# Which layer-norm reciprocal roots the Pool queue runs after the expert loop in a gated two-layer cross-attention kernel

A Trainium2 kernel in raw Bass, reviewed for correctness before it was run.

## The reference

~~~python
import numpy as np
import jax
import jax.numpy as jnp
def _softmax(x, axis=-1):
    return jax.nn.softmax(x, axis=axis)
def _gelu(x):
    return jax.nn.gelu(x, approximate=True)
def _silu(x):
    return jax.nn.silu(x)
def _sigmoid(x):
    return jax.nn.sigmoid(x)
def _layernorm(x, axis=-1, eps=1e-05):
    m = jnp.mean(x, axis=axis, keepdims=True)
    v = jnp.var(x, axis=axis, keepdims=True)
    return (x - m) / jnp.sqrt(v + eps)
def _scatter_add(tgt, idx, src, axis=0):
    return tgt.at[idx].add(src)
def _segment_sum(src, seg, n):
    return jax.ops.segment_sum(src, seg, n)
kernel_name = 'mk_flamingo_gated_d2_seqx_r8_4b49d9'
def setup_inputs(seed: int=0):
    np.random.seed(seed)
    _w = jnp.asarray
    def _rec_inputs():
        import jax
        import jax.numpy as jnp
        _rk = jax.random.key(seed)
        x = -0.0002928 + 1 * jax.random.normal(jax.random.fold_in(_rk, 1), (8, 128, 128), jnp.float32)
        _lenS = 128 - jax.random.randint(jax.random.fold_in(_rk, 7), (8,), 0, max(1, 128 // 4) + 1, jnp.int32)
        _lenS2 = 128 - jax.random.randint(jax.random.fold_in(_rk, 8), (8,), 0, max(1, 128 // 4) + 1, jnp.int32)
        _ctx_1024P = jax.random.normal(jax.random.fold_in(_rk, 11), (8, 16, 128), jnp.float32)
        _ctx_1024c = jax.random.dirichlet(jax.random.fold_in(_rk, 511), 0.3 * jnp.ones((16,), jnp.float32), (8, 128))
        _ctx_1024t = jnp.einsum('bsk,bkd->bsd', _ctx_1024c, _ctx_1024P)
        _ctx_1024t = _ctx_1024t * jax.lax.rsqrt(jnp.mean(jnp.square(_ctx_1024t)) + 1e-12) * 0.953939
        ctx_1024 = 4.13588e-05 + 0.999923 * (_ctx_1024t + 0.3 * jax.random.normal(jax.random.fold_in(_rk, 611), (8, 128, 128), jnp.float32))
        _g = jax.random.normal(jax.random.fold_in(_rk, 9001), (2, 2), jnp.float32)
        _g = jnp.sign(_g) * jnp.maximum(jnp.abs(_g), 1.0) + (_g == 0) * 1.0
        g_xattn = _g[0]
        g_ffn = _g[1]
        return (x, ctx_1024, g_xattn, g_ffn)
    x, ctx_1024, g_xattn, g_ffn = _rec_inputs()
    def _L0_xattn_setup():
        import jax, jax.numpy as jnp
        import numpy as np
        FEATURE_DIM = 128
        NUM_HEADS = 16
        HEAD_DIM = FEATURE_DIM // NUM_HEADS
        key = jax.random.key(seed)
        ks = jax.random.split(key, 11)
        B, SQ, SKV, D = (4, 128, 256, FEATURE_DIM)
        s = 1.0 / np.sqrt(D)
        return {'query': jax.random.normal(ks[0], (B, SQ, D), jnp.float32), 'key': jax.random.normal(ks[1], (B, SKV, D), jnp.float32), 'value': jax.random.normal(ks[2], (B, SKV, D), jnp.float32), 'wq': jax.random.normal(ks[3], (D, D), jnp.float32) * s, 'bq': jnp.zeros((D,), jnp.float32), 'wk': jax.random.normal(ks[4], (D, D), jnp.float32) * s, 'bk': jnp.zeros((D,), jnp.float32), 'wv': jax.random.normal(ks[5], (D, D), jnp.float32) * s, 'bv': jnp.zeros((D,), jnp.float32), 'wo': jax.random.normal(ks[6], (D, D), jnp.float32) * s, 'bo': jnp.zeros((D,), jnp.float32)}
    _L0_xattn_all = _L0_xattn_setup()
    _L0_xattn_in = {k: v for k, v in _L0_xattn_all.items() if k in ('wq', 'bq', 'wk', 'bk', 'wv', 'bv', 'wo', 'bo')}
    del _L0_xattn_all
    def _L0_ffn_setup():
        import jax, jax.numpy as jnp
        import numpy as np
        TOPK = 4
        N_GROUPS = 4
        TOPK_GROUPS = 2
        ROUTE_SCALE = 2.5
        def _gate(x2, Wg):
            T = x2.shape[0]
            E = Wg.shape[0]
            scores = x2 @ Wg.T
            s = jax.nn.sigmoid(scores)
            g = s.reshape(T, N_GROUPS, E // N_GROUPS)
            group_scores = g.max(axis=-1)
            _, gidx = jax.lax.top_k(group_scores, TOPK_GROUPS)
            group_mask = jnp.any(jax.nn.one_hot(gidx, N_GROUPS, dtype=jnp.bool_), axis=1)
            masked = jnp.where(group_mask[:, :, None], g, -jnp.inf).reshape(T, E)
            _, idx = jax.lax.top_k(masked, TOPK)
            w = jnp.take_along_axis(s, idx, axis=1)
            w = w / jnp.sum(w, axis=-1, keepdims=True)
            w = w * ROUTE_SCALE
            return (w.astype(x2.dtype), idx)
        key = jax.random.key(seed)
        ks = jax.random.split(key, 6)
        B, S, D, I, E = (2, 256, 128, 128, 16)
        scale = 0.02
        return {'x': jax.random.normal(ks[0], (B, S, D), dtype=jnp.float32), 'Wg': jax.random.normal(ks[1], (E, D), dtype=jnp.float32) * scale, 'W1': jax.random.normal(ks[2], (E, I, D), dtype=jnp.float32) * scale, 'b1': jnp.zeros((E, I), dtype=jnp.float32), 'W2': jax.random.normal(ks[3], (E, D, I), dtype=jnp.float32) * scale, 'b2': jnp.zeros((E, D), dtype=jnp.float32), 'W3': jax.random.normal(ks[4], (E, I, D), dtype=jnp.float32) * scale, 'b3': jnp.zeros((E, I), dtype=jnp.float32)}
    _L0_ffn_all = _L0_ffn_setup()
    _L0_ffn_in = {k: v for k, v in _L0_ffn_all.items() if k in ('Wg', 'W1', 'b1', 'W2', 'b2', 'W3', 'b3')}
    del _L0_ffn_all
    def _L1_xattn_setup():
        import jax, jax.numpy as jnp
        import numpy as np
        EMBED = 128
        B, I, J = (8, 256, 256)
        SCALE = EMBED ** (-0.5)
        key = jax.random.key(seed)
        ks = jax.random.split(key, 5)
        s = EMBED ** (-0.5)
        return {'q_in': jax.random.normal(ks[0], (B, I, EMBED), dtype=jnp.float32), 'k_v': jax.random.normal(ks[1], (B, J, EMBED), dtype=jnp.float32), 'Wq': jax.random.normal(ks[2], (EMBED, EMBED), dtype=jnp.float32) * s, 'bq': jnp.zeros((EMBED,), dtype=jnp.float32), 'Wk': jax.random.normal(ks[3], (EMBED, EMBED), dtype=jnp.float32) * s, 'bk': jnp.zeros((EMBED,), dtype=jnp.float32), 'Wv': jax.random.normal(ks[4], (EMBED, EMBED), dtype=jnp.float32) * s, 'bv': jnp.zeros((EMBED,), dtype=jnp.float32)}
    _L1_xattn_all = _L1_xattn_setup()
    _L1_xattn_in = {k: v for k, v in _L1_xattn_all.items() if k in ('Wq', 'bq', 'Wk', 'bk', 'Wv', 'bv')}
    del _L1_xattn_all
    def _L1_ffn_setup():
        import jax, jax.numpy as jnp
        import numpy as np
        D_MODEL = 128
        key = jax.random.key(seed)
        k_x, k_w, k_a1, k_a2 = jax.random.split(key, 4)
        x = jax.random.normal(k_x, (4, 256, D_MODEL), dtype=jnp.float32)
        weight = jax.random.normal(k_w, (D_MODEL, D_MODEL), dtype=jnp.float32) * 0.02
        aux_weight1 = jax.random.normal(k_a1, (D_MODEL, D_MODEL), dtype=jnp.float32) * 0.02
        aux_weight2 = jax.random.normal(k_a2, (D_MODEL, D_MODEL), dtype=jnp.float32) * 0.02
        bias = jnp.zeros((D_MODEL,), dtype=jnp.float32)
        return {'x': x, 'weight': weight, 'aux_weight1': aux_weight1, 'aux_weight2': aux_weight2, 'bias': bias}
    _L1_ffn_all = _L1_ffn_setup()
    _L1_ffn_in = {k: v for k, v in _L1_ffn_all.items() if k in ('weight', 'aux_weight1', 'aux_weight2', 'bias')}
    del _L1_ffn_all
    return {'x': x, 'ctx_1024': ctx_1024, 'g_xattn': g_xattn, 'g_ffn': g_ffn, 'L0_xattn_wq': _L0_xattn_in['wq'], 'L0_xattn_bq': _L0_xattn_in['bq'], 'L0_xattn_wk': _L0_xattn_in['wk'], 'L0_xattn_bk': _L0_xattn_in['bk'], 'L0_xattn_wv': _L0_xattn_in['wv'], 'L0_xattn_bv': _L0_xattn_in['bv'], 'L0_xattn_wo': _L0_xattn_in['wo'], 'L0_xattn_bo': _L0_xattn_in['bo'], 'L0_ffn_Wg': _L0_ffn_in['Wg'], 'L0_ffn_W1': _L0_ffn_in['W1'], 'L0_ffn_b1': _L0_ffn_in['b1'], 'L0_ffn_W2': _L0_ffn_in['W2'], 'L0_ffn_b2': _L0_ffn_in['b2'], 'L0_ffn_W3': _L0_ffn_in['W3'], 'L0_ffn_b3': _L0_ffn_in['b3'], 'L1_xattn_Wq': _L1_xattn_in['Wq'], 'L1_xattn_bq': _L1_xattn_in['bq'], 'L1_xattn_Wk': _L1_xattn_in['Wk'], 'L1_xattn_bk': _L1_xattn_in['bk'], 'L1_xattn_Wv': _L1_xattn_in['Wv'], 'L1_xattn_bv': _L1_xattn_in['bv'], 'L1_ffn_weight': _L1_ffn_in['weight'], 'L1_ffn_aux_weight1': _L1_ffn_in['aux_weight1'], 'L1_ffn_aux_weight2': _L1_ffn_in['aux_weight2'], 'L1_ffn_bias': _L1_ffn_in['bias']}
def reference(x, ctx_1024, g_xattn, g_ffn, L0_xattn_wq, L0_xattn_bq, L0_xattn_wk, L0_xattn_bk, L0_xattn_wv, L0_xattn_bv, L0_xattn_wo, L0_xattn_bo, L0_ffn_Wg, L0_ffn_W1, L0_ffn_b1, L0_ffn_W2, L0_ffn_b2, L0_ffn_W3, L0_ffn_b3, L1_xattn_Wq, L1_xattn_bq, L1_xattn_Wk, L1_xattn_bk, L1_xattn_Wv, L1_xattn_bv, L1_ffn_weight, L1_ffn_aux_weight1, L1_ffn_aux_weight2, L1_ffn_bias):
    import jax
    import jax.numpy as jnp
    def _L0_xattn_ref(query, key, value, wq, bq, wk, bk, wv, bv, wo, bo):
        import jax, jax.numpy as jnp
        import numpy as np
        FEATURE_DIM = 128
        NUM_HEADS = 16
        HEAD_DIM = FEATURE_DIM // NUM_HEADS
        B, SQ, D = query.shape
        H, HD = (NUM_HEADS, HEAD_DIM)
        q = (query @ wq.T + bq).reshape(B, SQ, H, HD).transpose(0, 2, 1, 3)
        k = (key @ wk.T + bk).reshape(B, -1, H, HD).transpose(0, 2, 1, 3)
        v = (value @ wv.T + bv).reshape(B, -1, H, HD).transpose(0, 2, 1, 3)
        scores = jnp.einsum('bhqd,bhkd->bhqk', q, k) / jnp.sqrt(jnp.asarray(HD, q.dtype))
        attn = jax.nn.softmax(scores, axis=-1)
        ctx = jnp.einsum('bhqk,bhkd->bhqd', attn, v)
        ctx = ctx.transpose(0, 2, 1, 3).reshape(B, SQ, D)
        return ctx @ wo.T + bo
    def _L0_ffn_ref(x, Wg, W1, b1, W2, b2, W3, b3):
        import jax, jax.numpy as jnp
        import numpy as np
        TOPK = 4
        N_GROUPS = 4
        TOPK_GROUPS = 2
        ROUTE_SCALE = 2.5
        def _gate(x2, Wg):
            T = x2.shape[0]
            E = Wg.shape[0]
            scores = x2 @ Wg.T
            s = jax.nn.sigmoid(scores)
            g = s.reshape(T, N_GROUPS, E // N_GROUPS)
            group_scores = g.max(axis=-1)
            _, gidx = jax.lax.top_k(group_scores, TOPK_GROUPS)
            group_mask = jnp.any(jax.nn.one_hot(gidx, N_GROUPS, dtype=jnp.bool_), axis=1)
            masked = jnp.where(group_mask[:, :, None], g, -jnp.inf).reshape(T, E)
            _, idx = jax.lax.top_k(masked, TOPK)
            w = jnp.take_along_axis(s, idx, axis=1)
            w = w / jnp.sum(w, axis=-1, keepdims=True)
            w = w * ROUTE_SCALE
            return (w.astype(x2.dtype), idx)
        shape = x.shape
        D = shape[-1]
        x2 = x.reshape(-1, D)
        weights, indices = _gate(x2, Wg)
        E = Wg.shape[0]
        y = jnp.zeros_like(x2)
        for e in range(E):
            we = jnp.sum(weights * (indices == e), axis=-1)
            h = jax.nn.silu(x2 @ W1[e].T + b1[e]) * (x2 @ W3[e].T + b3[e])
            y = y + (h @ W2[e].T + b2[e]) * we[:, None]
        return y.reshape(shape)
    def _L1_xattn_ref(q_in, k_v, Wq, bq, Wk, bk, Wv, bv):
        import jax, jax.numpy as jnp
        import numpy as np
        EMBED = 128
        B, I, J = (8, 256, 256)
        SCALE = EMBED ** (-0.5)
        q = q_in @ Wq + bq
        k = k_v @ Wk + bk
        v = k_v @ Wv + bv
        sim = jnp.einsum('bid,bjd->bij', q, k) * SCALE
        attn = jax.nn.softmax(sim, axis=-1)
        out = jnp.einsum('bij,bjd->bid', attn, v)
        return out
    def _L1_ffn_ref(x, weight, aux_weight1, aux_weight2, bias):
        import jax, jax.numpy as jnp
        import numpy as np
        D_MODEL = 128
        h = jnp.einsum('btc,cd->btd', x, weight)
        h = jnp.einsum('btc,cd->btd', h, aux_weight1)
        h = jnp.einsum('btc,cd->btd', h, aux_weight2)
        return jnp.tanh(h + bias)
    x = x + jnp.tanh(g_xattn[0]) * _L0_xattn_ref(_layernorm(x, axis=-1), ctx_1024, ctx_1024, L0_xattn_wq, L0_xattn_bq, L0_xattn_wk, L0_xattn_bk, L0_xattn_wv, L0_xattn_bv, L0_xattn_wo, L0_xattn_bo)
    x = x + jnp.tanh(g_ffn[0]) * _L0_ffn_ref(_layernorm(x, axis=-1), L0_ffn_Wg, L0_ffn_W1, L0_ffn_b1, L0_ffn_W2, L0_ffn_b2, L0_ffn_W3, L0_ffn_b3)
    x = x + jnp.tanh(g_xattn[1]) * _L1_xattn_ref(_layernorm(x, axis=-1), ctx_1024, L1_xattn_Wq, L1_xattn_bq, L1_xattn_Wk, L1_xattn_bk, L1_xattn_Wv, L1_xattn_bv)
    x = x + jnp.tanh(g_ffn[1]) * _L1_ffn_ref(_layernorm(x, axis=-1), L1_ffn_weight, L1_ffn_aux_weight1, L1_ffn_aux_weight2, L1_ffn_bias)
    return x
_drawn_inputs = setup_inputs
def setup_inputs(seed=0):
    import zlib
    import numpy as np
    out = dict(_drawn_inputs(seed))
    spreads = {'g_ffn': (-1.0, 0.6),
     'L0_xattn_bq': (0.0, 0.406),
     'L0_xattn_bk': (0.0, 2.0),
     'L0_xattn_bv': (0.0, 0.1),
     'L0_xattn_bo': (0.0, 0.1),
     'L0_ffn_b1': (0.0, 0.8),
     'L0_ffn_b2': (0.0, 0.387),
     'L0_ffn_b3': (0.0, 0.8),
     'L1_xattn_bq': (0.0, 1.844),
     'L1_xattn_bk': (0.0, 2.0),
     'L1_xattn_bv': (0.0, 0.404),
     'L1_ffn_bias': (0.0, 0.8)}
    factors = {'L0_ffn_W1': 8.0,
     'L0_ffn_W2': 8.0,
     'L0_ffn_W3': 8.0,
     'L1_ffn_weight': 7.528,
     'L1_ffn_aux_weight1': 7.318,
     'L1_ffn_aux_weight2': 7.412}
    for name, (base, spread) in spreads.items():
        noise = np.random.default_rng([zlib.crc32(name.encode()), seed]).standard_normal(out[name].shape)
        drawn = base * np.exp(spread * noise) if base else spread * noise
        out[name] = jnp.asarray(drawn.astype(out[name].dtype))
    for name, factor in factors.items():
        out[name] = (out[name] * factor).astype(out[name].dtype)
    return out
~~~

## The kernel before

This version failed with a data race:

~~~text
RaceCondition: Single-core race (core 0)
WRITE(var_eps) without proper synchronization with prior op READ(var_eps) which is Pool instruction #108, but this WRITE is only synchronized with Pool instructions through #106.
Prior Instruction I-521 :  PL TensorTensor wait:S[var_ready]>=5 out=[dt.float32@rstd_set:[[8, 128], [1, 4]]] in=[dt.float32@var_eps_set:[[8, 128], [1, 4]], dt.float32@minus_half_set:[[8, 128], [1, 4]]] op=AluOpType.pow  update:S[rstd_ready]++1
Current Instruction I-3083 : DVE TensorScalarPtr wait:S[vec]>=63 out=[dt.float32@var_eps_set:[[8, 128], [1, 4]]] in=[dt.float32@mv_set+1:[[16, 128], [2, 4]], 0.00001] op0=AluOpType.add reverse0=False op1=AluOpType.bypass reverse1=False apply_transpose=False is_tensor_scalar_addr=False is_scalar_tensor_tensor=False is_tensor_tensor_scan=False negate_second_output=False  update:S[var_ready]++1
~~~

Parts that the change does not touch are left out, as marked.

~~~python
import numpy as np
import concourse.bass as bass
from concourse import mybir
from contextlib import ExitStack
F32 = mybir.dt.float32
F32R = mybir.dt.float32r
BF16 = mybir.dt.bfloat16
F16 = mybir.dt.float16
U32 = mybir.dt.uint32
ALU = mybir.AluOpType
ACT = mybir.ActivationFunctionType
AX = mybir.AxisListType.X
P = 128
D = 128
B = 8
HALVES = 2
HB = B // HALVES
HT = HB * P
T = B * P
H = 16
HD = D // H
E = 16
G = 4
EG = E // G
EPS = 1e-5
ROUTE_SCALE = 2.5
BIG = 3.0e38
TAKEN = 3.3e38
A_WK, A_WQ, A_ID, A_COL = 0, D, 2 * D, 3 * D
A_W = 3 * D + 4
(W_V, W_O, W_Q1, W_K1, W_F, W_A1, W_A2, W_G, W_LOW) = (0, 256, 384, 512, 640, 768, 896, 1024, 1024 + E)
B_W = W_LOW + G * G
Q_PARTS = (0, 0, 0, 1, 1, 2)
K_PARTS = (0, 1, 2, 0, 1, 0)
MAX_ROW = HD * len(Q_PARTS)
TWO_ONES = 0x3F803F80
GROUPS = 4
GH = H // GROUPS
NG = B * GROUPS
ST_LAG = 9
AV_LAG = ST_LAG + 3
VC = 3 * HD + 1
RING = 4
SETS = (range(0, HB), range(HB, HB + 2), range(HB + 2, B))
STEPS = NG + AV_LAG + GROUPS
EARLY = 2
CHUNKS = ((0, 2), (2, 5), (5, 10), (10, 16))
STEP_EXP = 42
STEP_N2 = 32
HRING = 4
WEB = 4
AHEAD = 2
def flamingo(nc, x, ctx_t, w_a, w_b, rows, gates, b2, w_big, b_cols, out):
    scale0 = float(HD) ** -0.5
    scale1 = float(D) ** -0.5
    web_dram = nc.dram_tensor("web_dram", [E, T], F32, kind="Internal").ap()
    stack = ExitStack()
    with stack:
        def sb(name, shape, dt=F32):
            return stack.enter_context(nc.sbuf_tensor(name, shape, dt))
        def sem(name):
            return stack.enter_context(nc.semaphore(name))
# ... lines 63 to 66 left out
        def set_cols(k):
            return slice(0, len(SETS[k]) * P)
        def norm_range(norm, k):
            return seqs_range(k) if norm <= 2 else SETS[k]
        def flat(ap):
            return ap.rearrange("p b t -> p (b t)")
# ... lines 73 to 123 left out
        with ExitStack() as first:
            def once(name, shape, dt=F32):
                return first.enter_context(nc.sbuf_tensor(name, shape, dt))
# ... lines 127 to 138 left out
        y_t, q1_t, pr, pr_t, ff, fft, x4 = (ks_free[:, n * T:(n + 1) * T] for n in range(7))
        pr, pr_t, ff, fft, x4 = (t.rearrange("p (b t) -> p b t", b=B) for t in (pr, pr_t, ff, fft, x4))
        w_first = ctx_sb[:, 0:EARLY * 3 * D].rearrange("p (e w) -> p e w", e=EARLY)
        w_rest = ks_free[:, 0:(E - EARLY) * 3 * D].rearrange("p (e w) -> p e w", e=E - EARLY)
        negm1 = sb("negm1", [P, 2, B])
        den1 = sb("den1", [P, 2, B])
        ps = stack.enter_context(nc.psum_tensor("ps", [P, 8, 512], F32))
        ident = wa[:, A_ID:A_ID + P]
        x_in, ctx_in = ([sem(f"{n}_in{h}") for h in range(HALVES)] for n in ("x", "ctx"))
        wa_in, wb_in, row_in, gate_in, b2_in, bcol_in = (
            sem(n) for n in ("wa_in", "wb_in", "row_in", "gate_in", "b2_in", "bcol_in"))
        rows_in = [sem(f"rows_in{n}") for n in range(4)]
        negm_in = [sem(f"negm_in{n}") for n in range(2)]
        web_in = [sem(f"web_in{n}") for n in range(WEB)]
        raw_in = [sem(f"raw_in{n}") for n in range(len(CHUNKS))]
        wt_out = sem("wt_out")
        out_done = sem("out_done")
        vec = sem("vec")
        vec_u = sem("vec_u")
        pads, pools_ready = sem("pads"), sem("pools_ready")
        var_ready, rstd_ready, xn_ready, xn_tr, xn_t_ready = (
            sem(n) for n in ("var_ready", "rstd_ready", "xn_ready", "xn_tr", "xn_t_ready"))
        proj_ready, part1, rest_ready, part2, part3 = (
            sem(n) for n in ("proj_ready", "part1", "rest_ready", "part2", "part3"))
        v_proj, v_evac, v_part1, v_rest, v_part2, v_done = (
            sem(n) for n in ("v_proj", "v_evac", "v_part1", "v_rest", "v_part2", "v_done"))
        k1_proj, k1_evac, wf_mm, wf_evac, tg_ready, identb_ready, xb_ready, bcol_ready = (
            sem(n) for n in ("k1_proj", "k1_evac", "wf_mm", "wf_evac", "tg_ready", "identb_ready", "xb_ready",
                             "bcol_ready"))
        s_ready, max_done, negm_ready, t_ready, t_evac = (
            sem(n) for n in ("s_ready", "max_done", "negm_ready", "t_ready", "t_evac"))
        st_ready, exp_done, p2_pool, p2_vec, av_done = (
            sem(n) for n in ("st_ready", "exp_done", "p2_pool", "p2_vec", "av_done"))
        o_done, o_proj, x1_done = (sem(n) for n in ("o_done", "o_proj", "x1_done"))
        x_split, gate_mm, gate_evac, gate_exp, wts_ready, wts_tr, wt_evac, b2_ready, b2_mm, low_done = (
            sem(n) for n in ("x_split", "gate_mm", "gate_evac", "gate_exp", "wts_ready", "wts_tr", "wt_evac",
                             "b2_ready", "b2_mm", "low_done"))
        a_ready, c_ready, act_t, h0_done, mult_done, hi_done, w2_done = (
            sem(n) for n in ("a_ready", "c_ready", "act_t", "h0_done", "mult_done", "hi_done", "w2_done"))
        lo_done = [sem(f"lo_done{n}") for n in range(2)]
        w_hi, w13_lo, w2_lo = (sem(n) for n in ("w_hi", "w13_lo", "w2_lo"))
        y_evac, y_tr, q1_mm, q1_evac, s1_mm, negm1_done, p_done, p_tr, p_evac, av1_mm, f_mm, f_add, f_tanh, x4_done = (
            sem(n) for n in ("y_evac", "y_tr", "q1_mm", "q1_evac", "s1_mm", "negm1_done", "p_done", "p_tr", "p_evac",
                             "av1_mm", "f_mm", "f_add", "f_tanh", "x4_done"))
        def wait(eng, s, count):
            if not isinstance(count, int) or count > 0:
                eng.wait_ge(s, count)
        def tok(b):
            return slice(b * P, (b + 1) * P)
        def half(h):
            return slice(h * HT, (h + 1) * HT)
        def seqs(h):
            return slice(h * HB, (h + 1) * HB)
        def seqs_range(h):
            return range(h * HB, (h + 1) * HB)
        def w_of(e):
            if isinstance(e, int) and e < EARLY:
                return w_first[:, e:e + 1, :]
            return w_rest[:, bass.ds(e - EARLY, 1), :]
        def by_vec(j):
            return j % GROUPS == GROUPS - 1
        def wait_p2(eng, j):
            if j >= 0:
                if by_vec(j):
                    eng.wait_ge(p2_vec, j // GROUPS + 1)
                else:
                    eng.wait_ge(p2_pool, j - j // GROUPS + 1)
        def t_before_negm(b):
            return b + max(0, b - 3)
        def t_before_o(b):
            return min(B, b + 4) + b
        NORMS = [(1, 0), (1, 1), (2, 0), (2, 1), (3, 0), (4, 0), (3, 1), (3, 2), (4, 1), (4, 2)]
        def norm_count(norm, h):
            return NORMS.index((norm, h)) + 1
        def stage_bank(stage, k):
            n = ("experts", "norm 3", "queries", "scores", "probabilities", "values", "norm 4", "last").index(stage)
            return (6, 0, 2)[k] + n % 2
        def norm_bank(norm, h):
            return 4 + h if norm == 1 else (0, 6)[h] if norm == 2 else stage_bank(f"norm {norm}", h)
        def gate_bank(h):
            return (1, 7)[h]
        def wts_bank(h):
            return (0, 6)[h]
        block = stack.enter_context(nc.Block())
        @block.sync
        def _(sp):
            x_t = x.rearrange("b t d -> t b d")
            sp.dma_start(x0[:, seqs(0), :], x_t[:, seqs(0), :]).then_inc(x_in[0], 16)
            sp.dma_start(wa[:, :], w_a).then_inc(wa_in, 16)
            sp.dma_start(x0[:, seqs(1), :], x_t[:, seqs(1), :]).then_inc(x_in[1], 16)
            for h in range(HALVES):
                sp.dma_start(ctx_sb[:, half(h)], ctx_t[:, half(h)]).then_inc(ctx_in[h], 16)
            sp.dma_start(wb[:, :], w_b).then_inc(wb_in, 16)
            sp.dma_start(row_sb[:, :], rows.partition_broadcast(P)).then_inc(row_in, 16)
            sp.dma_start(gate_sb[:, :], gates.partition_broadcast(P)).then_inc(gate_in, 16)
            for n in range(4):
                dst, terms = (qs, Q_PARTS) if n % 2 else (ks, K_PARTS)
                sp.wait_ge(pads, n + 1)
                for part, ready in enumerate((part1, part2, part3)):
                    sp.wait_ge(ready, n + 1)
                    for r, term in enumerate(terms):
                        if term == part:
                            sp.dma_start(dst[r * HD:(r + 1) * HD, :, half(n // 2)],
                                         parts[n][:, part, :]).then_inc(rows_in[n], 16)
            sp.dma_start(b2_sb[:, :], b2).then_inc(b2_in, 16)
            sp.dma_start(bcol[:, :, 1:3], b_cols).then_inc(bcol_in, 16)
            def bring_weights(c):
                lo, hi = CHUNKS[c]
                dst = w_first if c == 0 else w_rest[:, lo - EARLY:hi - EARLY, :]
                sp.dma_start(dst, w_big[:, lo:hi, :]).then_inc(raw_in[c], 16)
            sp.wait_ge(v_proj, 4)
            sp.wait_ge(k1_proj, 2)
            bring_weights(0)
            for b in range(B):
                sp.wait_ge(t_evac, t_before_negm(b) + 1)
                sp.dma_start(qs[MAX_ROW:MAX_ROW + 2, :, tok(b)], negm_rows[:, b % 2, :]).then_inc(negm_in[b % 2], 16)
            def store_weights(h):
                sp.wait_ge(wt_evac, h + 1)
                sp.dma_start(web_dram[:, half(h)], wt_t[:, half(h)]).then_inc(wt_out, 16)
                sp.wait_ge(wt_out, 16 * (h + 1))
            def spread(u, e, s, h):
                wait(sp, mult_done, u - (WEB - 1))
                sp.dma_start(web[:, s, :], web_dram[bass.ds(e, 1), half(h)].partition_broadcast(P))\
                    .then_inc(web_in[s], 16)
            sp.wait_ge(st_ready, NG)
            bring_weights(1)
            store_weights(0)
            for s in range(WEB):
                spread(s, s, s, 0)
            bring_weights(2)
            bring_weights(3)
            with sp.Fori(WEB, E - WEB + 1, WEB) as e:
                for s in range(WEB):
                    spread(e + s, e + s, s, 0)
            store_weights(1)
            with sp.Fori(0, E - WEB + 1, WEB) as e:
                for s in range(WEB):
                    spread(e + (E + s), e + s, s, 1)
            out_t = out.rearrange("b t d -> t b d")
            for k in range(len(SETS)):
                sp.wait_ge(x4_done, k + 1)
                sp.dma_start(out_t[:, set_seqs(k), :], x4[:, set_seqs(k), :]).then_inc(out_done, 16)
            sp.wait_ge(out_done, 16 * len(SETS))
        @block.gpsimd
        def _(pool):
            def root(norm, k):
                bs = norm_range(norm, k)
                pool.wait_ge(var_ready, norm_count(norm, k))
                pool.tensor_tensor(rstd[:, bs.start:bs.stop], var_eps[:, bs.start:bs.stop],
                                   minus_half[:, bs.start:bs.stop], ALU.pow).then_inc(rstd_ready, 1)
            pool.memset(minus_half[:, :], -0.5).then_inc(pools_ready, 1)
            pool.memset(ks[:, :, 0:HT].bitcast(U32), TWO_ONES).then_inc(pads, 1)
            pool.wait_ge(pools_ready, 1)
            for h in range(HALVES):
                root(1, h)
            pool.memset(qs[:, :, 0:HT].bitcast(U32), 0).then_inc(pads, 1)
            pool.memset(ks[:, :, HT:T].bitcast(U32), TWO_ONES).then_inc(pads, 1)
            pool.memset(qs[:, :, HT:T].bitcast(U32), 0).then_inc(pads, 1)
            pool.memset(v_parts[:, :, VC - 1:VC], 1.0).then_inc(pools_ready, 1)
            for h in range(HALVES):
                hv = slice(h * HB * H, (h + 1) * HB * H)
                vf = flat(xn[:, seqs(h), :]).rearrange("p (n d) -> p n d", d=HD)
                pool.wait_ge(v_part1, h + 1)
                pool.tensor_tensor(vf, vf, v_parts[:, hv, 2 * HD:3 * HD], ALU.subtract).then_inc(v_rest, 1)
                pool.wait_ge(v_part2, h + 1)
                pool.tensor_tensor(v_parts[:, hv, 0:HD], vf, v_parts[:, hv, HD:2 * HD], ALU.subtract).then_inc(v_done, 1)
            def split13(e):
                pool.wait_ge(w_hi, e + 1)
                pool.tensor_tensor(wl[:, bass.ds(e, 1), 0:2 * D], w_of(e)[:, :, 0:2 * D],
                                   wh[:, bass.ds(e, 1), 0:2 * D].bitcast(F32), ALU.subtract).then_inc(w13_lo, 1)
            for j in range(NG):
                if j == STEP_N2 - ST_LAG:
                    root(2, 0)
                if j in (NG - 6, NG - 2):
                    split13(0 if j == NG - 6 else 1)
                if not by_vec(j):
                    pool.wait_ge(exp_done, j + 1)
                    wait(pool, av_done, j - RING + 1)
                    pool.tensor_tensor(p2[:, j % RING, :], pe[:, j % RING, :], p1[:, j % RING, :],
                                       ALU.subtract).then_inc(p2_pool, 1)
            def weight(u, s, w):
                pool.wait_ge(web_in[w], (u - w) * (16 // WEB) + 16)
                pool.wait_ge(h0_done, u + 1)
                if not isinstance(u, int) or u >= HRING:
                    pool.wait_ge(lo_done[s], u - HRING + 2 - s)
                pool.tensor_tensor(hw[:, w, :], h0[:, s, :], web[:, w, :], ALU.mult).then_inc(mult_done, 1)
            def low_h(u, w):
                pool.wait_ge(hi_done, u + 1)
                pool.tensor_tensor(hl[:, w, :], hw[:, w, :], hh[:, w, :].bitcast(F32),
                                   ALU.subtract).then_inc(lo_done[1], 2)
            for u in range(2 * E):
                if EARLY <= u + AHEAD < E:
                    split13(u + AHEAD)
                if u >= 4 and u % 2 == 0:
                    low_h(u - 3, (u - 3) % HRING)
                weight(u, u % 2, u % WEB)
                if u == 1:
                    root(2, 1)
                if u == E + 5:
                    root(3, 0)
            for norm, k in NORMS[3:]:
                root(norm, k)
        @block.scalar
        def _(act):
            act.wait_ge(wa_in, 16)
            def first_part(n):
                col = A_COL + (1 - n % 2)
                act.wait_ge(proj_ready, n + 1)
                act.activation(parts[n][:, 0, :], ps[:, n, :], ACT.Identity, bias=wa[:, col:col + 1]).then_inc(part1, 1)
            def second_part(n):
                act.wait_ge(rest_ready, n + 1)
                act.activation(parts[n][:, 1, :], rest[:, n % 2, :], ACT.Copy).then_inc(part2, 1)
            for h in range(HALVES):
                first_part(2 * h)
                act.wait_ge(xn_tr, h + 1)
                act.activation(xn_t[:, half(h)], ps[:, 4 + h, :], ACT.Copy).then_inc(xn_t_ready, 1)
                second_part(2 * h)
                first_part(2 * h + 1)
                second_part(2 * h + 1)
            act.activation(identb[:, :], ident, ACT.Copy).then_inc(identb_ready, 1)
            act.wait_ge(gate_in, 16)
            act.activation(tg[:, :], gate_sb[:, :], ACT.Tanh).then_inc(tg_ready, 1)
            for h in range(HALVES):
                act.wait_ge(k1_proj, h + 1)
                act.activation(k1_t[:, half(h)], ps[:, 4 + h, :], ACT.Identity,
                               bias=wa[:, A_COL + 3:A_COL + 4]).then_inc(k1_evac, 1)
            for n in range(2):
                act.wait_ge(wf_mm, n + 1)
                act.activation(wf[:, n, :], ps[:, 7, 0:D], ACT.Copy).then_inc(wf_evac, 1)
            act.wait_ge(pools_ready, 2)
            for h in range(HALVES):
                hv = slice(h * HB * H, (h + 1) * HB * H)
                vf = flat(xn[:, seqs(h), :]).rearrange("p (n d) -> p n d", d=HD)
                act.wait_ge(v_evac, 2 * h + 2)
                act.activation(v_parts[:, hv, 2 * HD:3 * HD], vf, ACT.Copy).then_inc(v_part1, 1)
                act.wait_ge(v_rest, h + 1)
                act.activation(v_parts[:, hv, HD:2 * HD], vf, ACT.Copy).then_inc(v_part2, 1)
            act.wait_ge(bcol_in, 16)
            act.activation(bcol[:, :, 0:1], bcol[:, :, 1:2], ACT.Copy, scale=0.5).then_inc(bcol_ready, 1)
            act.wait_ge(b2_in, 16)
            act.activation(b2_twice[:, :], b2_sb[:, :], ACT.Copy, scale=2.0).then_inc(b2_ready, 1)
            def norm_out(norm, k):
                bs = norm_range(norm, k)
                columns, src = slice(bs.start * P, bs.stop * P), ps[:, norm_bank(norm, k), 0:len(bs) * P]
                act.wait_ge(xn_tr, norm_count(norm, k))
                if norm == 2:
                    act.activation(xh[:, columns], src, ACT.Copy)
                act.activation(xn_t[:, columns], src, ACT.Copy).then_inc(xn_t_ready, 1)
            def gate_exponential(h):
                act.wait_ge(gate_evac, h + 1)
                act.activation(sg[:, seqs(h), :], raw[:, seqs(h), :], ACT.Exp, scale=-1.0).then_inc(gate_exp, 1)
            def high_w(e):
                if isinstance(e, int):
                    act.wait_ge(raw_in[[e < hi for lo, hi in CHUNKS].index(True)], 16)
                act.activation(wh[:, bass.ds(e, 1), :], w_of(e), ACT.Copy).then_inc(w_hi, 1)
            def high_h(u):
                w = u % HRING
                act.wait_ge(mult_done, u + 1)
                wait(act, w2_done, u - (HRING - 1))
                act.activation(hh[:, w, :], hw[:, w, :], ACT.Copy).then_inc(hi_done, 1)
            def first_product(u, e, s):
                act.wait_ge(a_ready, u + 1)
                wait(act, h0_done, u - 1)
                act.activation(a1[:, s, :], ps[:, s, :], ACT.Identity,
                               bias=bcol[:, bass.ds(e, 1), 1:2].rearrange("p e o -> p (e o)"))
                act.activation(th[:, s, :], ps[:, s, :], ACT.Tanh, scale=0.5,
                               bias=bcol[:, bass.ds(e, 1), 0:1].rearrange("p e o -> p (e o)")).then_inc(act_t, 1)
            for step in range(STEPS):
                if step == STEP_N2 + 2:
                    norm_out(2, 0)
                if step == STEP_N2 + 4:
                    gate_exponential(0)
                if step in (STEP_EXP - 6, STEP_EXP - 4):
                    high_w(0 if step == STEP_EXP - 6 else 1)
                j = step - ST_LAG
                if j == 0:
                    act.wait_ge(rows_in[2], 16 * len(K_PARTS))
                    act.wait_ge(rows_in[3], 16 * len(Q_PARTS))
                if 0 <= j < NG:
                    act.wait_ge(st_ready, j + 1)
                    wait_p2(act, j - RING)
                    act.activation(pe[:, j % RING, :], ps[:, 2 + j % 2, :], ACT.Exp, scale=scale0)
                    wait(act, av_done, j - RING + 1)
                    act.activation(p1[:, j % RING, :], ps[:, 2 + j % 2, :], ACT.Exp, scale=scale0).then_inc(exp_done, 1)
                if step % GROUPS == 1:
                    b = step // GROUPS - 1
                    if 0 <= b < B:
                        act.wait_ge(t_ready, t_before_negm(b) + 1)
                        if b >= 2:
                            act.wait_ge(negm_in[b % 2], 16 * (b // 2))
                        act.activation(negm_rows[:, b % 2, :], ps[0:2 * H, 6, 0:P // 2].bitcast(BF16),
                                       ACT.Copy).then_inc(t_evac, 1)
                    b = step // GROUPS - 4
                    if 0 <= b < B:
                        act.wait_ge(t_ready, t_before_o(b) + 1)
                        wait(act, o_proj, b - 1)
                        act.activation(o_t[:, b % 2, :], ps[:, 6, 0:P], ACT.Copy).then_inc(t_evac, 1)
                if step in (STEP_EXP + 1, STEP_EXP + 3):
                    u = (step - STEP_EXP - 1) // 2
                    high_w(u + AHEAD)
                    first_product(u, u, u)
            def y_out(k):
                h, first = divmod(SETS[k].start, HB)
                act.wait_ge(w2_done, E * (h + 1))
                act.activation(y_t[:, set_tok(k)], ps[:, 4 + h, first * P:(first + len(SETS[k])) * P],
                               ACT.Copy).then_inc(y_evac, 1)
            def queries(k):
                act.wait_ge(q1_mm, k + 1)
                act.activation(q1_t[:, set_tok(k)], ps[:, stage_bank("queries", k), set_cols(k)], ACT.Identity,
                               bias=wa[:, A_COL + 2:A_COL + 3]).then_inc(q1_evac, 1)
            def exponentials(k):
                act.wait_ge(negm1_done, k + 1)
                for i, b in enumerate(SETS[k]):
                    e = act.activation(pr[:, b, :], ps[:, stage_bank("scores", k), tok(i)], ACT.Exp, scale=scale1,
                                       bias=negm1[:, 1, b:b + 1], accum_out=den1[:, 0, b:b + 1])
                e.then_inc(p_done, 1)
            def last_tanh(k):
                act.wait_ge(f_add, k + 1)
                act.activation(fft[:, set_seqs(k), :], ff[:, set_seqs(k), :], ACT.Tanh).then_inc(f_tanh, 1)
            for u in range(EARLY, 2 * E):
                if u + AHEAD < E:
                    high_w(u + AHEAD)
                if u >= 3:
                    high_h(u - 3)
                first_product(u, u % E, u % 2)
                if u == 4:
                    norm_out(2, 1)
                if u == 7:
                    gate_exponential(1)
                if u == E + 3:
                    y_out(0)
                if u == E + 9:
                    norm_out(3, 0)
                if u == E + 11:
                    queries(0)
                if u == E + 14:
                    exponentials(0)
            for u in range(2 * E - 3, 2 * E):
                high_h(u)
            late = (1, 2)
            for k in late:
                y_out(k)
            norm_out(4, 0)
            for k in late:
                norm_out(3, k)
            for k in late:
                queries(k)
            last_tanh(0)
            for k in late:
                exponentials(k)
            for k in late:
                norm_out(4, k)
            for k in late:
                last_tanh(k)
        @block.tensor
        def _(pe_):
            def norm_turn(norm, k):
                pe_.wait_ge(xn_ready, norm_count(norm, k))
                turn_sequences(norm_range(norm, k), norm_bank(norm, k))
            def gate_scores(h):
                pe_.wait_ge(xn_t_ready, norm_count(2, h))
                for i in range(HB):
                    m = pe_.matmul(ps[:, gate_bank(h), i * E:(i + 1) * E], xn_t[:, tok(h * HB + i)],
                                   wb[:, W_G:W_G + E], start=True, stop=True)
                m.then_inc(gate_mm, 1)
            def turn_weights(h):
                pe_.wait_ge(wts_ready, h + 1)
                pe_.wait_ge(low_done, h + 1)
                for i in range(HB):
                    t = pe_.transpose(ps[0:E, wts_bank(h), tok(i)], wts[:, h * HB + i, :], ident)
                t.then_inc(wts_tr, 1)
            def turn_sequences(bs, bank):
                for i, b in enumerate(bs):
                    t = pe_.transpose(ps[:, bank, tok(i)], xn[:, b, :], ident)
                t.then_inc(xn_tr, 1)
            pe_.wait_ge(wa_in, 16)
            for h in range(HALVES):
                pe_.wait_ge(ctx_in[h], 16)
                pe_.matmul(ps[:, 2 * h, :], wa[:, A_WK:A_WK + D], ctx_sb[:, half(h)], start=True,
                           stop=True).then_inc(proj_ready, 1)
                pe_.wait_ge(xn_ready, h + 1)
                turn_sequences(seqs_range(h), 4 + h)
                pe_.wait_ge(xn_t_ready, h + 1)
                pe_.matmul(ps[:, 2 * h + 1, :], wa[:, A_WQ:A_WQ + D], xn_t[:, half(h)], start=True,
                           stop=True).then_inc(proj_ready, 1)
            pe_.wait_ge(wb_in, 16)
            for n in range(4):
                wait(pe_, v_evac, n - 1)
                for i in range(2):
                    m = pe_.matmul(ps[:, 6 + n % 2, i * 2 * D:(i + 1) * 2 * D], ctx_sb[:, tok(2 * n + i)],
                                   wb[:, W_V:W_V + 2 * D], start=True, stop=True)
                m.then_inc(v_proj, 1)
            for h in range(HALVES):
                pe_.matmul(ps[:, 4 + h, :], wb[:, W_K1:W_K1 + D], ctx_sb[:, half(h)], start=True,
                           stop=True).then_inc(k1_proj, 1)
            pe_.wait_ge(v_evac, 4)
            pe_.matmul(ps[:, 7, 0:D], wb[:, W_A1:W_A1 + D], wb[:, W_A2:W_A2 + D], start=True,
                       stop=True).then_inc(wf_mm, 1)
            pe_.wait_ge(wf_evac, 1)
            pe_.matmul(ps[:, 7, 0:D], wb[:, W_F:W_F + D], wf[:, 0, :], start=True, stop=True).then_inc(wf_mm, 1)
            def up(u):
# ... lines 540 to 723 left out
        def _(dve):
# ... lines 725 to 738 left out
            def scaled(src, bs):
# ... lines 740 to 742 left out
                return s
            def normalise(norm, k, src):
                dve.wait_ge(rstd_ready, norm_count(norm, k))
                scaled(src, norm_range(norm, k)).then_inc(xn_ready, 1)
            def norm_low(h):
                dve.wait_ge(xn_t_ready, norm_count(2, h))
# ... lines 749 to 1003 left out
def kernel(**inputs):
# ... lines 1005 to 1029 left out
    for name in arrays:
        arrays[name] = np.ascontiguousarray(arrays[name])
        args.append(nc.dram_tensor(name, arrays[name].shape, F32, kind="ExternalInput").ap())
    args.append(nc.dram_tensor("out", (B, P, D), F32, kind="ExternalOutput").ap())
# ... lines 1034 to 1037 left out
~~~

## The change

Each layer norm takes its reciprocal root on the Pool engine: the Vector engine writes `var_eps`, Pool raises it to the power -0.5 into `rstd`, and two counting semaphores pass the turns in the order of the list `NORMS`. The roots of norms 1 and 2 and of the first set of norm 3 are issued inside the earlier Pool loops, so that set 0 runs ahead during the experts. The closing loop now starts at the entry (4, 0), so that each of the ten roots is issued exactly once and in list order.

~~~diff
--- before.py
+++ after.py
@@ -335,9 +335,9 @@
                 if u == 1:
                     root(2, 1)
                 if u == E + 5:
                     root(3, 0)
-            for norm, k in NORMS[3:]:
+            for norm, k in NORMS[NORMS.index((4, 0)):]:
                 root(norm, k)
         @block.scalar
         def _(act):
             act.wait_ge(wa_in, 16)
~~~

## The check

The check is the build for the chip, then a run in the instruction-level simulator with its race detector on. The run must end, and the outputs must be finite and agree with the reference within bounds. The ways it can end:

A. it passes
B. a data race: two accesses to the same memory (SBUF, PSUM or DRAM) that nothing orders, a PSUM bank conflict among them
C. a semaphore race: a wait that different increments can meet, or an increment or clear that is not ordered with a wait and can change what the wait sees
D. deadlock or hang: instructions wait on each other for ever, whether the build finds the cycle, the simulator stops, or the run times out
E. NaN or inf turns up in an output or on the way
F. wrong values: finite, but they differ from the reference by more than the check allows
G. a read of memory that was never written or still holds another tile's data, or an access out of bounds
H. the build refuses the kernel: no space, an operand or instruction that the hardware rules do not allow, or a check of the builder such as low-precision accumulation
I. the chip stops the program with an error

## The review, before the run

**Root counts (the changed code).** `NORMS` is (1,0), (1,1), (2,0), (2,1), (3,0), (4,0), (3,1), (3,2), (4,1), (4,2).
- Pool issues `root(1, h)` twice, `root(2, 0)` at `j == STEP_N2 - ST_LAG` (23, below `NG` = 32), `root(2, 1)` at `u == 1`, and `root(3, 0)` at `u == E + 5` = 21. Those are entries 0 to 4.
- `NORMS.index((4, 0))` is 5, so the tail issues the remaining five. That makes ten roots, each once and in list order.
- Before the change, `NORMS[3:]` repeated (2,1) and (3,0), giving twelve.
- The reported reader waits for `var_ready` >= 5 and reads columns 0 to 3, which fits (3,0). By instruction count it is the repeat: Pool #108 lies just past the last `weight`, while the first `root(3, 0)` is over a dozen instructions earlier.

**`var_eps`.** Vector writes it and Pool reads it.
- The failing write is the one for (4,0). Its last reader is now `root(3, 0)` at `u == 21`.
- Vector passed that read at `dve.wait_ge(rstd_ready, norm_count(norm, k))` with count 5. The old report also shows Vector already ordered through Pool #106, which is later.
- Columns 4 to 7 for (3,1) and (3,2) were last read by `root(2, 1)`, covered by count 4. Norms (4,1) and (4,2) follow roots 7 and 8 in the same way.

**`rstd`.** Pool overwrites columns 0 to 3 for (4,0) after `var_ready` >= 6. That increment comes after Vector's reads for (3,0), because the data of norm 4 depends on them. With no spare increments, `rstd_ready` reads 6 to 10 for the last five norms, equal to `norm_count`. The two extra increments that would have released `normalise` early are gone.

**Pool loop counters.** These are unchanged. `low_h` runs for u = 4, 6, ..., 30, which is 14 times by 2, so `lo_done[1]` reaches 28. `weight(31)` asks for 31 - 4 + 2 - 1 = 28, so it is met.

**Order on Scalar.** The late sequence is `norm_out(4, 0)`, then (3,1), (3,2), then (4,1), (4,2), which agrees with `NORMS`. `last_tanh(0)` comes before `exponentials(1)`. It would deadlock if Vector put `f_add` of set 0 behind the probabilities of set 1.

**PSUM.** `stage_bank` gives set 0 banks 6/7, set 1 banks 0/1 and set 2 banks 2/3; expert sums stay in 4/5. The Trainium skill's PSUM page makes any two engines in one bank and quadrant a collision, so the alternation matters. For set 1, queries reuse bank 0 after the expert turn is read and scores reuse bank 1 after `norm_out`. Probabilities follow `q1_evac`, and values follow `p_done`. Every reuse has a natural data dependency before it, and the sets share no bank.

**SBUF reuse.** `y_t` to `fft` lie over the raw weights `w_rest` (columns 0 to 5375 of `ks_free`). High and Pool-side low splits end by u = 13, and `y_out(0)` waits for `w2_done` >= 16. `x4` starts at 6144 and is clear of them. `norm_out(4, k)` rewrites `xn_t` only after Scalar waited for `q1_mm` of that set in `queries`.

**Output.** The store waits for `x4_done` per set; the final wait for 48 on `out_done` needs all three transfers.

**Numerics.** No arithmetic changes. Repeated roots would have recomputed from the same buffer, so dropping them loses no result.

**Least trusted place.** The tail after Vector's variance for (4,0) deserves the least trust. The previous run stopped there, so the last five roots, the late sets and the final comparison were never exercised. The Vector and Tensor queues for this stretch are left out. They must issue (4,0) before (3,1), as Pool and Scalar do.

Chances: A 0.72, B 0.10, C 0.02, D 0.06, E 0.01, F 0.06, G 0.01, H 0.01, I 0.01.

Forecast: A

## The result

The version passed the check.

## Why

**Each root once.** The closing loop is now `for norm, k in NORMS[NORMS.index((4, 0)):]:`, which starts at index 5. The entries before it are issued by hand: `root(1, h)` twice, `root(2, 0)`, `root(2, 1)` and `root(3, 0)`. That makes ten roots for ten entries, in list order. The old `NORMS[3:]` gave twelve, because it issued (2,1) and (3,0) again.

**The earlier run decides which read was at fault.** Count Pool's instructions without waits. There are 12 before the `j` loop. That loop adds 24 subtractions, one root and two splits, which makes 39. The `u` loop adds 14 `split13`, 14 `low_h`, 32 `weight` and two roots, which makes 101. The old tail's repeats of (2,1) and (3,0) are then 102 and 103.

The report names #108 as the reader and says the write is "only synchronized with Pool instructions through #106". Those two numbers lie two apart, as 103 and 101 do. So #106 fits `weight(31)` and #108 fits the repeated (3,0). The constant offset of five is not explained by anything shown. The planned `root(3, 0)` at `u == 21` is number 86 in this count, well inside what Vector was already ordered after.

**`var_eps`.** The write that raced covers four columns from 0 and follows a read with `var_ready` >= 5, so it belongs to (4,0). Its last reader is now the planned `root(3, 0)`. Before using that root, Vector waits at `dve.wait_ge(rstd_ready, norm_count(norm, k))` with 5. The repeat had no such consumer before that write: the report shows Vector ordered only through #106 there.

**`rstd_ready`.** The semaphore now rises by exactly one per entry, so a value of 6 means that (4,0) is done. In the old version the repeats would have brought it to 6 and 7 before the root of (4,0). `normalise` could then have scaled by the roots of (3,0), still in columns 0 to 3. That consequence is not run, since the race ended the run first.

**The opposite slip.** Starting one entry later, at (3,1), would leave (4,0) without a root. At most nine increments could then reach `rstd_ready`, while (4,2) waits for 10, so the run could not end. This is not run.

**Queue order.** Pool follows `NORMS`, and Scalar's tail runs (4,0), (3,1), (3,2), (4,1), (4,2). The Vector and Tensor bodies for this stretch are left out. That they agree is known from the pass, which needs all three `x4_done` increments and right values, and not from their text.

**Not settled.** The pass shows that bank reuse in the late sets raised no race, but the lines that order Tensor and Vector there are not printed. The error against the bound is not shown either.

## On a chip

The pass does not show that the chip's `Exp`, `Tanh` and Pool `pow` results stay within the same bounds. The Trainium skill's page "ScalarE: Activation LUTs" gives the table functions error budgets, 400 ULP for exp, and nothing shown tells how the simulator computes these functions or `pow`. Timing on a chip is also open, since nothing shown measures it.

## The review in hindsight

The forecast was right. The step that decided it was the count of roots: five issued by hand, five in the new tail, each entry of `NORMS` once. The review then tied the reported reader to the repeat and not to the planned `root(3, 0)`. It used the report's own "through #106" to show that the planned read was already covered.

It also saw the second half of the old fault: the two extra increments of `rstd_ready` would have released `normalise` early.

Two steps were thinner than they read. The placing of #108 was given as "just past the last `weight`" without the count that supports it; the count gives 101 for `weight(31)` and 103 for the repeat. "Every reuse has a natural data dependency before it" was an inference about Tensor and Vector lines that are left out, so it rested on data flow and not on a quoted wait. The review did name those two queues as the part it could not see, and the pass agrees with it there.

## What to carry to other kernels

When some entries of a list are issued early by hand and a closing loop issues the rest, count how often each entry is issued; the number must be one. A repeated entry can do harm twice: it adds a late read that the next write of that buffer may not be ordered after, and it adds an increment that can let later counted waits on that semaphore come true too soon. When a race report names an instruction number, count the queue out to see which of two similar instructions it is before judging the fix.
